# A change to a kernel

A Trainium2 kernel in Tile for eight cores. Each change is traced through the code before it is run; then its result is given, and at the end why.

## The inputs

From the reference program:

~~~python
kernel_name = 'mk_cond_seq_d2_seqx_r4_830f2a'
~~~

The reference program's inputs, by name, type and shape, before any split over the cores:

~~~text
x: bfloat16 [8, 512, 256]
cond_256: bfloat16 [8, 64]
L0_cond_attn_gamma_w: bfloat16 [256, 64]
L0_cond_attn_beta_w: bfloat16 [256, 64]
L0_cond_W_q: bfloat16 [256, 256]
L0_cond_W_k: bfloat16 [256, 256]
L0_cond_W_v: bfloat16 [256, 256]
L0_cond_W_o: bfloat16 [256, 256]
L0_cond_attn_alpha_w: bfloat16 [256, 64]
L0_cond_ffn_gamma_w: bfloat16 [256, 64]
L0_cond_ffn_beta_w: bfloat16 [256, 64]
L0_cond_gate_w: bfloat16 [1024, 256]
L0_cond_hidden_w: bfloat16 [1024, 256]
L0_cond_out_w: bfloat16 [256, 1024]
L0_cond_out_b: bfloat16 [256]
L0_cond_ffn_alpha_w: bfloat16 [256, 64]
L1_cond_norm_w: bfloat16 [256, 64]
L1_cond_up_w: bfloat16 [2048, 256]
L1_cond_down_w: bfloat16 [256, 1024]
~~~

## The kernel

This version passes the check below.

~~~python
from contextlib import ExitStack
import numpy as np
import concourse.bass as bass
import concourse.tile as tile
from concourse import mybir
from concourse.kernels.custom_comms.operand import get_peer_info
from concourse.libnrt import PhysicalAddress, logical_to_physical_core_id
from concourse.masks import make_identity
BF = mybir.dt.bfloat16
F16 = mybir.dt.float16
F32 = mybir.dt.float32
I32 = mybir.dt.int32
ALU = mybir.AluOpType
ACT = mybir.ActivationFunctionType
AX = mybir.AxisListType
ET = mybir.EngineType
P = 128
D = 256
H = 16
FF = 1024
EPS = 1e-6
SAFE = 60.0
def input_shard_spec():
    b = ("core_a", "core_b", "hbm")
    return {
        "x": (b, None, None), "cond_256": (b, None),
        "L0_cond_gate_w": (b, None), "L0_cond_hidden_w": (b, None), "L1_cond_up_w": (b, None),
        "L0_cond_out_w": (None, b), "L1_cond_down_w": (None, b),
    }
def kernel(tc, ins, outs):
    nc = tc.nc
    out = outs[0]
    PSUM = bass.MemoryType.PSUM
    hm_d = nc.inline_tensor((np.arange(P)[:, None] // 16 == np.arange(8)[None, :]).astype(np.float32))
    with (
        tc.sbuf_pool(name="cst", bufs=1) as cst,
        tc.sbuf_pool(name="wk", bufs=2) as wk,
        ExitStack() as es,
        ExitStack() as ms,
    ):
        ms.enter_context(tc.manual_schedule(engines={ET.PE, ET.Activation, ET.DVE, ET.SP, ET.Pool}))
        ybuf = cst.tile([P, 8, 4, D], BF, name="ybuf")
        gh = cst.tile([P, 8, 2, 2, P], BF, name="gh")
        od = cst.tile([P, 8, 2 * D + 2], BF, name="od")
        uT = cst.tile([P, 8, 2, D], BF, name="uT")
        cc = es.enter_context(tc.collective(replica_groups=[list(range(8))],
                                            shared_outs=[ybuf[:], gh[:], od[:], uT[:]], sems=7))
        ident = cst.tile([P, P], BF, name="ident")
        make_identity(nc, ident[:])
        warm = cst.tile([P, 4], F32, name="warm")
        nc.gpsimd.memset(warm[:], -0.5)
        def load(eng, n, shape, pat, **kw):
            t = cst.tile(shape, BF, name="n_" + n)
            eng.dma_start(t[:], ins[n].rearrange(pat, **kw))
            return t
        x_sb = cst.tile([P, 4, D], BF, name="x_sb")
        nc.sync.dma_start(x_sb[:], ins["x"][0].rearrange("(p q) d -> p q d", p=P))
        cond_names = [
            "L0_cond_attn_gamma_w", "L0_cond_attn_beta_w", "L0_cond_attn_alpha_w",
            "L0_cond_ffn_gamma_w", "L0_cond_ffn_beta_w", "L0_cond_ffn_alpha_w", "L1_cond_norm_w",
        ]
        cw = cst.tile([P, 7, 2, 64], BF, name="cw")
        tb = cst.tile([P, 64], BF, name="tb")
        hm = cst.tile([P, 8], F32, name="hm")
        wn = {}
        for i in range(2):
            nc.scalar.dma_start(cw[:, i], ins[cond_names[i]].rearrange("(c p) t -> p c t", p=P))
        nc.sync.dma_start(tb[:], ins["cond_256"][0:1, :].broadcast_to([P, 64]))
        for n in ("W_k", "W_q", "W_v"):
            wn[n] = load(nc.sync, "L0_cond_" + n, [P, 2, D], "(c p) i -> p c i", p=P)
        nc.gpsimd.dma_start(hm[:], hm_d[:, :])
        gs = load(nc.gpsimd, "L0_cond_gate_w", [P, D], "p i -> p i")
        hs = load(nc.gpsimd, "L0_cond_hidden_w", [P, D], "p i -> p i")
        os_ = load(nc.sync, "L0_cond_out_w", [P, 2, P], "(c p) i -> p c i", p=P)
        ds_ = load(nc.sync, "L1_cond_down_w", [P, 2, P], "(c p) i -> p c i", p=P)
        us = load(nc.sync, "L1_cond_up_w", [P, 2, D], "(c p) i -> p c i", p=P)
        for i in range(2, 7):
            nc.sync.dma_start(cw[:, i], ins[cond_names[i]].rearrange("(c p) t -> p c t", p=P))
        won = load(nc.sync, "L0_cond_W_o", [P, 2, D], "(c p) i -> p c i", p=P)
        outb = load(nc.sync, "L0_cond_out_b", [1, D], "(o d) -> o d", o=1)
        exps = cst.tile([P, 1], F32, name="exps")
        nc.scalar.activation(exps[:], warm[:, 0:1], ACT.Exp)
        ones_f = cst.tile([P, P], F32, name="ones_f")
        nc.vector.memset(ones_f[:], 1.0)
        ones_b = cst.tile([P, P], BF, name="ones_b")
        nc.vector.memset(ones_b[:], 1.0)
        vaug = cst.tile([P, 4, H, 17], BF, name="vaug")
        nc.vector.memset(vaug[:, :, :, 16:17], 1.0)
        wkM = cst.tile([P, 2, 2, D], BF, name="wkM")
        nc.vector.memset(wkM[:], 0.0)
        def rsqrt(dst, ss, n):
            v = wk.tile([P, n], F32, name=f"rs_v{n}")
            nc.gpsimd.tensor_scalar(v[:], ss, 1.0 / D, EPS, ALU.mult, ALU.add)
            nc.gpsimd.tensor_tensor(dst, v[:], warm[:, 0:n], ALU.pow)
        def sumsq_a(acc, src):
            j = wk.tile([P, D], BF, name="sqa")
            nc.scalar.activation(j[:], src, ACT.Square, accum_out=acc)
        def sumsq_v(acc, src):
            j = wk.tile([P, D], BF, name="sqj")
            nc.vector.scalar_tensor_tensor(j[:], src, 1.0, src, ALU.mult, ALU.mult, accum_out=acc)
        ss = cst.tile([P, 4], F32, name="ss1")
        for q in range(2):
            sumsq_v(ss[:, q : q + 1], x_sb[:, q])
        for q in range(2, 4):
            sumsq_a(ss[:, q : q + 1], x_sb[:, q])
        r1 = cst.tile([P, 4], F32, name="r1")
        rsqrt(r1[:], ss[:], 4)
        xn = cst.tile([P, 4, D], BF, name="xn")
        cv = cst.tile([P, 7, 2], F32, name="cv")
        def cond_vec(lo, hi, eng):
            n = 2 * (hi - lo)
            cprod = cst.tile([P, n, 64], F32, name=f"cprod{lo}")
            eng.tensor_tensor(
                cprod[:], cw[:, lo:hi].rearrange("p a c t -> p (a c) t"),
                tb[:].unsqueeze(1).broadcast_to([P, n, 64]), ALU.mult)
            return cprod
        def cond_red(cprod, lo, hi):
            nc.vector.tensor_reduce(cv[:, lo:hi].rearrange("p a c -> p (a c)"), cprod[:], AX.X, ALU.add)
        cond_red(cond_vec(0, 2, nc.vector), 0, 2)
        for q in range(4):
            nc.vector.tensor_scalar(xn[:, q], x_sb[:, q], r1[:, q : q + 1], None, ALU.mult)
        o_nat = cst.tile([P, 4, D], BF, name="o_nat")
        oT = cst.tile([P, 2, 512], BF, name="oT")
        hT = cst.tile([P, 2, 512], BF, name="hT")
        h2T = cst.tile([P, 2, 512], BF, name="h2T")
        h3T = cst.tile([P, 2, 512], BF, name="h3T")
        qT = cst.tile([P, 2, 512], BF, name="qT")
        kM = cst.tile([P, 2, 2, 512], BF, name="kM")
        x2 = cst.tile([P, 4, D], F32, name="x2")
        x3 = cst.tile([P, 4, D], F32, name="x3")
        yo = cst.tile([P, 4, D], BF, name="yo")
        aT = cst.tile([P, 8, 512], BF, name="aT")
        wT = {n: cst.tile([P, 2, D], BF, name="t" + n) for n in ("W_q", "W_k", "W_v")}
        woT = cst.tile([P, 2, D], BF, name="woT")
        wo_s = cst.tile([P, 2, D], BF, name="wo_s")
        dq = cst.tile([P, 8, D], F16, name="dq")
        dT = cst.tile([P, 8, D], BF, name="dT")
        owT = cst.tile([P, 8, D], BF, name="owT")
        arow = cst.tile([P, D], BF, name="arow")
        wm = cst.tile([P, 2], F32, name="wm")
        brow = cst.tile([1, D], BF, name="brow")
        def evac_v(dst, ps):
            nc.vector.tensor_copy(dst, ps)
        def evac_a(dst, ps):
            nc.scalar.copy(dst, ps)
        ident16 = cst.tile([P, P], F16, name="ident16")
        nc.gpsimd.tensor_copy(ident16[:], ident[:])
        def tr_blocks(pool, dst, srcs, evac, idn=None, dt=BF):
            ps = pool.tile([P, 8, P], dt, name="g")
            for i, s in enumerate(srcs):
                nc.tensor.transpose(ps[:, i], s, ident[:] if idn is None else idn)
            evac(dst, ps[:, 0 : len(srcs)])
        def w256(pool, src, dst, evac):
            tr_blocks(pool, dst[:].rearrange("p k (c o) -> p (k c) o", c=2),
                      [src[:, c, k * P : (k + 1) * P] for k in range(2) for c in range(2)], evac)
        def tq(q):
            return bass.ds(q * P, P)
        def td(t, q):
            return t[:].rearrange("p q d -> p (q d)")[:, bass.ds(q * D, D)]
        def tile_oT(pool, q):
            ps = pool.tile([P, 2, P], BF, name="g")
            for c in range(2):
                nc.tensor.transpose(ps[:, c], o_nat[:].rearrange("p q d -> p (q d)")[:, bass.ds(q * D + c * P, P)], ident[:])
            nc.vector.tensor_copy(oT[:, :, tq(q)], ps[:])
        def tile_wo(pool, q):
            ps = pool.tile([P, D], F32, name="g")
            for k in range(2):
                nc.tensor.matmul(ps[:], oT[:, k, tq(q)], woT[:, k], start=k == 0, stop=k == 1)
            nc.vector.tensor_tensor(td(x2, q), ps[:], td(x_sb, q), ALU.add)
        def sums(xin, q, act):
            s1 = wk.tile([P, 1], F32, name="s1q", bufs=4)
            (sumsq_a if act else sumsq_v)(s1[:], td(xin, q))
            return s1
        def rs(s1):
            r = wk.tile([P, 1], F32, name="rq", bufs=4)
            rsqrt(r[:], s1[:], 1)
            return r
        def xnorm(xin, q, r, eng):
            t = wk.tile([P, D], BF, name="xq", bufs=4)
            if eng is nc.scalar:
                nc.scalar.mul(t[:], td(xin, q), r[:])
            else:
                eng.tensor_scalar(t[:], td(xin, q), r[:], 1.0, ALU.mult, ALU.mult)
            return t
        def norm_T(t, dst, q, gi, bi, act):
            ps = psG.tile([P, 2, P], BF, name="g")
            for c in range(2):
                nc.tensor.transpose(ps[:, c], t[:, c * P : (c + 1) * P], ident[:])
            for c in range(2):
                d_ = dst[:, c, tq(q)]
                g_, b_ = cv[:, gi, c : c + 1], cv[:, bi, c : c + 1] if bi is not None else 0.0
                if act:
                    nc.scalar.activation(d_, ps[:, c], ACT.Identity, bias=b_, scale=g_)
                elif bi is None:
                    nc.vector.tensor_scalar(d_, ps[:, c], g_, None, ALU.mult)
                else:
                    nc.vector.tensor_scalar(d_, ps[:, c], g_, b_, ALU.mult, ALU.add)
        def ffn1_mm(pool, name, q, g, off=False):
            t = tq(q)
            ghf = gh[:].rearrange("p r i k o -> p (r i k o)")
            ps = pool.tile([P, 2, 2, P], F32, name=name)
            for i in range(2):
                for f in range(2):
                    for k in range(2):
                        nc.tensor.matmul(ps[:, i, f], ghf[:, bass.ds(g * 1024 + f * 512 + i * 256 + k * P, P)], h2T[:, k, t],
                                         start=k == 0, stop=k == 1)
            th = wk.tile([P, 2, P], F32, name="th")
            nc.scalar.activation(th[:], ps[:, 0], ACT.Tanh, scale=0.5)
            hb = None
            if off:
                hb = wk.tile([P, 2, P], BF, name="hb")
                nc.scalar.copy(hb[:], ps[:, 1])
            return ps, th, hb
        def ffn1_mul(pg, q, g):
            ps, th, hb = pg
            u = wk.tile([P, 2, P], BF, name="u")
            nc.vector.scalar_tensor_tensor(u[:], th[:], 1.0, ps[:, 0], ALU.add, ALU.mult)
            (nc.vector if hb is None else nc.gpsimd).tensor_tensor(
                aT[:, bass.ds(2 * g, 2), tq(q)], u[:], ps[:, 1] if hb is None else hb[:], ALU.mult)
        def ffn1_g(pool, name, q, g, off=False):
            ffn1_mul(ffn1_mm(pool, name, q, g, off), q, g)
        def out_a(pool, q):
            ps = pool.tile([P, D], F32, name="g")
            nc.tensor.matmul(ps[:], ones_b[0:1, :], brow[:], start=True, stop=False)
            for f in range(4):
                nc.tensor.matmul(ps[:], aT[:, f, tq(q)], owT[:, f], start=False, stop=False)
            return ps
        def out_b(ps, q):
            for f in range(4, 8):
                nc.tensor.matmul(ps[:], aT[:, f, tq(q)], owT[:, f], start=False, stop=f == 7)
            nc.vector.tensor_tensor(td(x3, q), ps[:], td(x2, q), ALU.add)
        def ffn1_out(pool, q):
            out_b(out_a(pool, q), q)
        with (
            tc.tile_pool(name="psS", bufs=2, space=PSUM) as psS,
            tc.tile_pool(name="psO", bufs=2, space=PSUM) as psO,
            tc.tile_pool(name="psG", bufs=2, space=PSUM) as psG,
            tc.sbuf_pool(name="pT", bufs=10) as ppT,
        ):
            def heat(n):
                dummy = psO.tile([P, P], F32, name="o")
                for _ in range(n):
                    nc.tensor.matmul(dummy[:], ident[:], ident[:], start=True, stop=True)
            heat(24)
            pw = psS.tile([P, 2, 4, 2, P], BF, name="s")
            for i, w in enumerate((wn["W_k"], wn["W_q"])):
                for k in range(2):
                    for c in range(2):
                        nc.tensor.transpose(pw[:, i, 2 * k + c, 0], w[:, c, k * P : (k + 1) * P], ident[:])
            for e in range(2):
                nc.scalar.copy(wkM[:, e].rearrange("p k (c g e d) -> p (k c) g e d", c=2, g=4, e=2)[:, :, :, e],
                               pw[:, 0, :, 0].rearrange("p a (g e d) -> p a g e d", g=4, e=2)[:, :, :, e])
            pv = psS.tile([P, 2, 4, 2, P], BF, name="s")
            for k in range(2):
                for c in range(2):
                    nc.tensor.transpose(pv[:, 0, 2 * k + c, 0], wn["W_v"][:, c, k * P : (k + 1) * P], ident[:])
            nc.vector.tensor_copy(wT["W_v"][:].rearrange("p k (c o) -> p (k c) o", c=2), pv[:, 0, :, 0])
            nc.scalar.copy(wT["W_q"][:].rearrange("p k (c o) -> p (k c) o", c=2), pw[:, 1, :, 0])
            gh_m = cst.tile([P, 4, P], BF, name="gh_m")
            od_m = cst.tile([P, 2 * D + 2], BF, name="od_m")
            up_m = cst.tile([P, 4, P], BF, name="up_m")
            def send(i, dst, src):
                inc = cc.remote_dma_broadcast_einops(dst, src, remote_sem=cc.sems[4 + i], repeat="R p f -> S p R f")
                cc.wait_inc(cc.sems[4 + i], inc, acquire=[dst])
            tr_blocks(psG, gh_m[:], [w[:, k * P : (k + 1) * P] for w in (gs, hs) for k in range(2)], evac_a)
            send(0, gh[:].rearrange("p r i k o -> p r (i k o)"), gh_m[:].rearrange("p a o -> p (a o)"))
            dsum = cst.tile([P, 1], F32, name="dsum")
            nc.vector.tensor_reduce(dsum[:], ds_[:], AX.XY, ALU.add, apply_absolute_value=True)
            nc.vector.tensor_copy(od_m[:, 2 * D : 2 * D + 1], dsum[:])
            nc.vector.tensor_tensor(od_m[:, 2 * D + 1 :], dsum[:], od_m[:, 2 * D : 2 * D + 1], ALU.subtract)
            tr_blocks(psG, od_m[:, 0 : 2 * D].rearrange("p (a o) -> p a o", a=4), [w[:, c] for w in (os_, ds_) for c in range(2)], evac_a)
            send(1, od[:], od_m[:])
            ph = [psS.tile([P, 4, P], BF, name="s"), psO.tile([P, 4, P], BF, name="o")]
            for c in range(2):
                for q in range(4):
                    nc.tensor.transpose(ph[c][:, q], xn[:, q, c * P : (c + 1) * P], ident[:])
            hT4 = hT[:].rearrange("p c (q t) -> p c q t", q=4)
            nc.scalar.activation(hT4[:, 0], ph[0][:], ACT.Identity, bias=cv[:, 1, 0:1], scale=cv[:, 0, 0:1])
            nc.vector.tensor_scalar(hT4[:, 1], ph[1][:], cv[:, 0, 1:2], cv[:, 1, 1:2], ALU.mult, ALU.add)
            heat(13)
            def q_proj(ps, c, t0, n):
                t = slice(t0, t0 + n)
                for k in range(2):
                    nc.tensor.matmul(ps, wT["W_q"][:, k, c * P : (c + 1) * P], hT[:, k, t], start=k == 0, stop=k == 1)
                nc.vector.tensor_copy(qT[:, c, t], ps)
            def k_mm(ps, c, e, t0, n):
                for k in range(2):
                    nc.tensor.matmul(ps, wkM[:, e, k, c * P : (c + 1) * P], hT[:, k, t0 : t0 + n], start=k == 0, stop=k == 1)
            def k_proj(c, e):
                ps = psG.tile([P, 512], F32, name="g")
                k_mm(ps[:], c, e, 0, 512)
                nc.vector.tensor_copy(kM[:, e, c], ps[:])
            def q_g(c, t0, n):
                q_proj(psG.tile([P, n], F32, name="g")[:], c, t0, n)
            def v_proj(g):
                ps = psG.tile([P, 2, D], F32, name="g")
                for i in range(2):
                    for k in range(2):
                        nc.tensor.matmul(ps[:, i], hT[:, k, (2 * g + i) * P : (2 * g + i + 1) * P], wT["W_v"][:, k],
                                         start=k == 0, stop=k == 1)
                nc.vector.tensor_copy(vaug[:, 2 * g : 2 * g + 2, :, 0:16], ps[:].rearrange("p a (h d) -> p a h d", h=H))
            k0 = [psG.tile([P, 256], F32, name="g") for _ in range(2)]
            for e in range(2):
                k_mm(k0[e][:], 0, e, 0, 256)
            nc.vector.tensor_copy(kM[:, 0, 0, 0:256], k0[0][:])
            nc.scalar.copy(kM[:, 1, 0, 0:256], k0[1][:])
            q_proj(psO.tile([P, P], F32, name="o")[:], 0, 0, P)
            k1 = psO.tile([P, 2, 256], F32, name="o")
            for e in range(2):
                k_mm(k1[:, e], 0, e, 256, 256)
            nc.vector.tensor_copy(kM[:, :, 0, 256:512], k1[:])
            def S_step(q, c, j0, kp):
                s = psS.tile([P, 2, 2, 2, P], F32, name="s")
                for e in range(2):
                    for kc in range(2):
                        for i in range(2):
                            r = 32 * (j0 + i)
                            k0_ = (2 * kp + kc) * P
                            nc.tensor.matmul(s[:, i, e, kc], kM[r : r + 32, e, c, k0_ : k0_ + P],
                                             qT[r : r + 32, c, q * P : (q + 1) * P], start=True, stop=True)
                pt = ppT.tile([P, 2, 2, 2, P], BF, name="pt")
                nc.scalar.activation(pt[:], s[:], ACT.Exp, scale=0.25)
                return pt
            def new_o():
                hold["o"] = psO.tile([P, 512], F32, name="o")
                hold["open"] = False
            def AV_half(q, c, j0, pts, kp):
                hold["open"] = kp == 0
                o = hold["o"][:, 0:68].rearrange("p (h d) -> p h d", h=4)
                n = 8 * kp
                for i in range(2):
                    for e in range(2):
                        for kc in range(2):
                            nc.tensor.matmul(o[:, 2 * i + e], pts[kp][:, i, e, kc],
                                             vaug[:, 2 * kp + kc, 8 * c + 2 * (j0 + i) + e], start=n == 0, stop=n == 15)
                            n += 1
                if kp == 0:
                    return
                h0 = 8 * c + 2 * j0
                rec = wk.tile([P, 4, 1], F32, name="rec")
                nc.vector.reciprocal(rec[:], o[:, :, 16:17])
                dst = o_nat[:, q, h0 * 16 : h0 * 16 + 64].rearrange("p (h d) -> p h d", h=4)
                nc.vector.tensor_tensor(dst, o[:, :, 0:16], rec[:].broadcast_to([P, 4, 16]), ALU.mult)
            def AV(st):
                AV_half(*st, 0)
                AV_half(*st, 1)
            wsum = cst.tile([P, 1], F32, name="wsum")
            def down_a():
                nc.vector.tensor_reduce(wsum[:], od[:, :, 2 * D :], AX.XY, ALU.add)
            def down_b():
                ps = psG.tile([P, 1], F32, name="g")
                nc.tensor.matmul(ps[:], ones_f[:], wsum[:], start=True, stop=True)
                nc.vector.tensor_scalar(wm[:, 0:1], ps[:], 1.0 / (D * FF), 1e-5, ALU.mult, ALU.max)
                nc.vector.reciprocal(wm[:, 1:2], wm[:, 0:1])
            def down_c(hf, op):
                t = slice(4 * hf, 4 * hf + 4)
                if op == 0:
                    nc.gpsimd.tensor_scalar(dq[:, t], od[:, t, D : 2 * D], wm[:, 1:2], 1536.0, ALU.mult, ALU.add)
                elif op == 1:
                    nc.vector.tensor_scalar(dq[:, t], dq[:, t], 1537.0, 1535.0, ALU.min, ALU.max)
                else:
                    nc.vector.tensor_scalar(dT[:, t], dq[:, t], -1536.0, None, ALU.add)
            def ow_mul(hf):
                t = slice(4 * hf, 4 * hf + 4)
                nc.gpsimd.tensor_tensor(owT[:, t], od[:, t, 0:D], arow[:].unsqueeze(1).broadcast_to([P, 4, D]), ALU.mult)
            def cond_a():
                hold["cp"] = cond_vec(2, 7, nc.gpsimd)
            def cond_b():
                cond_red(hold["cp"], 2, 7)
                nc.vector.tensor_scalar(cv[:, 6], cv[:, 6], 1.0, None, ALU.add)
                for c in range(2):
                    nc.gpsimd.tensor_scalar(wo_s[:, c], won[:, c], cv[:, 2, c : c + 1], 1.0, ALU.mult, ALU.mult)
                dg = cst.tile([P, 2, P], BF, name="dg")
                for c in range(2):
                    nc.vector.tensor_scalar(dg[:, c], ident[:], cv[:, 5, c : c + 1], None, ALU.mult)
                hold["dg"] = dg
            def alpha_row():
                ps = psG.tile([P, D], F32, name="g")
                for c in range(2):
                    nc.tensor.matmul(ps[:, c * P : (c + 1) * P], ones_b[:], hold["dg"][:, c], start=True, stop=True)
                nc.vector.tensor_scalar(arow[:], ps[:], 0.5, None, ALU.mult)
                nc.vector.scalar_tensor_tensor(brow[:], arow[0:1, :], 2.0, outb[:], ALU.mult, ALU.mult)
            def up_send():
                tr_blocks(psG, up_m[:], [us[:, a, k * P : (k + 1) * P] for k in range(2) for a in range(2)], evac_v)
                send(2, uT[:].rearrange("p r k o -> p r (k o)"), up_m[:].rearrange("p a o -> p (a o)"))
            kf = cst.tile([P, 2, 512], BF, name="kf")
            mx = cst.tile([P, 2, 2], F32, name="mx")
            def bound_p(c):
                nc.gpsimd.tensor_tensor(kf[:, c], kM[:, 0, c], kM[:, 1, c], ALU.add)
            def bound_k(c):
                nc.vector.tensor_reduce(mx[:, 1, c : c + 1], kf[:, c], AX.X, ALU.max, apply_absolute_value=True)
            def bound_q(c):
                nc.vector.tensor_reduce(mx[:, 0, c : c + 1], qT[:, c], AX.X, ALU.max, apply_absolute_value=True)
            def bound_a():
                prod = cst.tile([P, 2], F32, name="prod")
                nc.vector.tensor_tensor(prod[:], mx[:, 0], mx[:, 1], ALU.mult)
                hold["prod"] = prod
            def bound_b():
                ps = psG.tile([1, 2, 8], F32, name="g")
                for c in range(2):
                    nc.tensor.matmul(ps[:, c], hold["prod"][:, c : c + 1], hm[:], start=True, stop=True)
                bm = cst.tile([1, 1], F32, name="bm")
                nc.vector.tensor_reduce(bm[:], ps[:], AX.XY, ALU.max)
                nc.vector.tensor_scalar(flag[:], bm[:], SAFE / 0.25, None, ALU.is_gt)
            def rload():
                hold["redo"] = nc.values_load(flag[0:1, 0:1], skip_runtime_bounds_check_because="a comparison wrote 0 or 1")
            flag = cst.tile([1, 1], I32, name="flag")
            hold = {}
            def heat_g(n):
                for _ in range(n // 2):
                    nc.tensor.matmul(hold["o"][:, 256:512], ident[:], hT[:, 0, 0:256], start=not hold["open"], stop=not hold["open"])
            L = lambda f, *a: lambda: f(*a)
            def wo_n(q):
                tile_wo(psG, q)
                hold["s2", q] = sums(x2, q, False)
                hold["r2", q] = rs(hold["s2", q])
            def out_1(q):
                hold["po"] = out_a(psG, q)
            def out_n(q):
                out_b(hold["po"], q)
                hold["s3", q] = sums(x3, q, False)
                hold["r3", q] = rs(hold["s3", q])
            def x_n(key, xin, q):
                hold["x" + key, q] = xnorm(xin, q, hold["r" + key, q], nc.vector)
            def n2(q):
                norm_T(hold["x2", q], h2T, q, 3, 4, False)
            def n3(q):
                norm_T(hold["x3", q], h3T, q, 6, None, False)
            G = lambda q, g: L(ffn1_g, psG, "g", q, g)
            fill = {
                0: (0, [L(k_proj, 1, 0)], 0, [L(k_proj, 1, 1)]),
                1: (0, [L(q_g, 1, 0, 512), cond_a], 0, [L(q_g, 0, P, 384)]),
                2: (0, [L(v_proj, 0), L(bound_p, 0)], 0, [L(v_proj, 1)]),
                3: (8, [up_send], 6, [cond_b, L(bound_p, 1)]),
                4: (6, [down_a, L(bound_q, 0)], 4, [L(w256, psG, wo_s, woT, evac_v), alpha_row]),
                5: (4, [L(tile_oT, psG, 0), L(ow_mul, 0)], 4, [L(wo_n, 0), down_b, L(bound_q, 1)]),
                6: (6, [L(x_n, "2", x2, 0), L(ow_mul, 1), L(bound_k, 0)], 6, [L(n2, 0)]),
                7: (2, [G(0, 0)], 2, [G(0, 1)]),
                8: (2, [G(0, 2), L(down_c, 0, 0)], 2, [G(0, 3)]),
                9: (6, [L(tile_oT, psG, 1), L(bound_k, 1)], 2, [L(out_1, 0), L(wo_n, 1)]),
                10: (2, [L(out_n, 0), L(x_n, "2", x2, 1), bound_a], 6, [L(n2, 1), L(down_c, 1, 0)]),
                11: (2, [L(x_n, "3", x3, 0), G(1, 0)], 2, [G(1, 1), L(down_c, 0, 1)]),
                12: (2, [G(1, 2), L(n3, 0)], 2, [G(1, 3), bound_b]),
                13: (6, [L(tile_oT, psG, 2), L(down_c, 1, 1), L(down_c, 0, 2)], 2, [L(out_1, 1), L(down_c, 1, 2), L(wo_n, 2)]),
                14: (4, [L(out_n, 1), L(x_n, "2", x2, 2)], 6, [rload, L(n2, 2), L(x_n, "3", x3, 1)]),
                15: (4, [G(2, 0), L(n3, 1)], 8, []),
            }
            done = []
            for pi in range(16):
                st = (pi // 4, pi // 2 % 2, pi % 2 * 2)
                pts = []
                for kp in range(2):
                    pts.append(S_step(*st, kp))
                    whole = {(3, 0): 0, (3, 1): 1, (4, 0): 2, (4, 1): 3}.get((pi, kp))
                    if whole is not None or (pi > 4 and kp == 0):
                        new_o()
                    if pi > 2:
                        heat_g(fill[pi][2 * kp])
                    if whole is not None:
                        AV(done[whole])
                    elif pi > 4:
                        AV_half(*done[pi - 1], kp)
                    for fn in fill[pi][2 * kp + 1]:
                        fn()
                done.append((*st, pts))
            st = {}
            def f2_gate(q):
                gl = wk.tile([P, 2, 512], BF, name="gl")
                psg = psS.tile([P, 2, 512], F32, name="s")
                for n in range(2):
                    for k in range(2):
                        nc.tensor.matmul(psg[:, n], h3T[:, k, q * P : (q + 1) * P],
                                         uT[:, 4 + 2 * n : 6 + 2 * n, k], start=k == 0, stop=k == 1)
                nc.scalar.activation(gl[:], psg[:], ACT.Gelu)
                st[q] = gl
            def f2_val(q, via_act=False):
                psv = psS.tile([P, 2, 512], F32, name="s")
                f2_val_n(q, psv, 0)
                f2_val_n(q, psv, 1, via_act)
            def f2_val_n(q, psv, n, via_act=False):
                for k in range(2):
                    nc.tensor.matmul(psv[:, n], h3T[:, k, q * P : (q + 1) * P],
                                     uT[:, 2 * n : 2 * n + 2, k], start=k == 0, stop=k == 1)
                if n == 0:
                    return
                hq = wk.tile([P, 2, 512], BF, name="hq")
                st[q] = (st[q], psv, hq)
                if via_act:
                    f2_vb(q)
            def f2_vb(q):
                gl, psv, hq = st[q]
                vb = wk.tile([P, 2, 512], BF, name="vb")
                nc.scalar.copy(vb[:], psv[:])
                st[q] = (gl, vb, hq)
            def f2_mul(q, eng=nc.vector):
                gl, psv, hq = st[q]
                eng.tensor_tensor(hq[:], psv[:], gl[:], ALU.mult)
            def f2_max(q):
                hq = st[q][2]
                am = wk.tile([P, 1], F32, name="am")
                nc.vector.tensor_reduce(am[:], hq[:].rearrange("p a b -> p (a b)"), AX.X, ALU.max, apply_absolute_value=True)
                st[q] = (hq, am)
            def f2_q(q):
                hq, am = st[q]
                sc = wk.tile([P, 2], F32, name="sc")
                nc.vector.tensor_scalar(sc[:, 1:2], am[:], 1e-5, 1.0 / 127.0, ALU.max, ALU.mult)
                nc.vector.reciprocal(sc[:, 0:1], sc[:, 1:2])
                qi = wk.tile([P, 8, P], F16, name="qi")
                nc.vector.tensor_scalar(qi[:].rearrange("p a b -> p (a b)"), hq[:].rearrange("p a b -> p (a b)"),
                                        sc[:, 0:1], 1536.0, ALU.mult, ALU.add)
                dsc = wk.tile([P, 1], F32, name="dsc")
                nc.vector.tensor_tensor(dsc[:], sc[:, 1:2], wm[:, 0:1], ALU.mult)
                st[q] = (qi, dsc)
            def f2_tr(q):
                qi, dsc = st[q]
                pst = psG.tile([P, 8, P], F16, name="g")
                for f in range(8):
                    nc.tensor.transpose(pst[:, f], qi[:, f], ident16[:])
                qT2 = wk.tile([P, 8, P], BF, name="qT2")
                nc.scalar.activation(qT2[:], pst[:], ACT.Copy, bias=-1536.0)
                st[q] = (qT2, dsc)
            def f2_down(q, yo_too=True):
                qT2, dsc = st[q]
                psy = psO.tile([P, D], F32, name="o")
                for f in range(8):
                    nc.tensor.matmul(psy[:], qT2[:, f], dT[:, f], start=f == 0, stop=f == 7)
                st[q] = (psy, dsc)
                if yo_too:
                    f2_yo(q)
            def f2_yo(q):
                psy, dsc = st[q]
                nc.vector.scalar_tensor_tensor(yo[:, q], psy[:], dsc[:], x3[:, q], ALU.mult, ALU.add)
            def heat_s(n):
                dummy = psS.tile([P, 512], F32, name="s")
                for _ in range(n):
                    nc.tensor.matmul(dummy[:], ident[:], hT[:, 0], start=True, stop=True)
            new_o()
            AV(done[15])
            with tc.If(hold["redo"] != 0):
                with tc.For_i(0, 2) as c, tc.For_i(0, 2) as e, tc.For_i(0, 4) as q:
                    qs = wk.tile([P, P], BF, name="qs")
                    ks = wk.tile([P, 512], BF, name="ks")
                    nc.vector.tensor_copy(qs[:], qT[:].rearrange("p c t -> p (c t)")[:, bass.ds(c * 512 + q * P, P)])
                    nc.vector.tensor_copy(ks[:], kM[:].rearrange("p e c t -> p (e c t)")[:, bass.ds(e * 1024 + c * 512, 512)])
                    for j in range(4):
                        s = psS.tile([P, 512], F32, name="s")
                        nc.tensor.matmul(s[:], qs[32 * j : 32 * j + 32], ks[32 * j : 32 * j + 32], start=True, stop=True)
                        mr = wk.tile([P, 2], F32, name="mr")
                        nc.vector.tensor_reduce(mr[:, 0:1], s[:], AX.X, ALU.max)
                        nc.vector.tensor_scalar(mr[:, 1:2], mr[:, 0:1], -0.25, None, ALU.mult)
                        pe_ = wk.tile([P, 512], BF, name="pe_")
                        nc.scalar.activation(pe_[:], s[:], ACT.Exp, bias=mr[:, 1:2], scale=0.25)
                        pst = psG.tile([P, 4, P], BF, name="g")
                        for kc in range(4):
                            nc.tensor.transpose(pst[:, kc], pe_[:, kc * P : (kc + 1) * P], ident[:])
                        pq = wk.tile([P, 4, P], BF, name="pq")
                        nc.vector.tensor_copy(pq[:], pst[:])
                        o = psO.tile([P, 17], F32, name="o")
                        for kc in range(4):
                            nc.tensor.matmul(o[:], pq[:, kc], vaug[:].rearrange("p k h d -> p (k h d)")[
                                :, bass.ds(c * 136 + e * 17 + (kc * H + 2 * j) * 17, 17)], start=kc == 0, stop=kc == 3)
                        rec = wk.tile([P, 1], F32, name="rrec")
                        nc.vector.reciprocal(rec[:], o[:, 16:17])
                        nc.vector.tensor_scalar(o_nat[:].rearrange("p q d -> p (q d)")[
                            :, bass.ds(q * D + c * P + e * 16 + j * 32, 16)], o[:, 0:16], rec[:], None, ALU.mult)
                with tc.For_i(0, 3) as q:
                    tile_oT(psG, q)
                    tile_wo(psG, q)
                    t = xnorm(x2, q, rs(sums(x2, q, False)), nc.vector)
                    norm_T(t, h2T, q, 3, 4, False)
                    with tc.For_i(0, 4) as g:
                        ffn1_g(psG, "g", q, g)
                    ffn1_out(psG, q)
                    t = xnorm(x3, q, rs(sums(x3, q, False)), nc.vector)
                    norm_T(t, h3T, q, 6, None, False)
            heat_s(3)
            tile_oT(psG, 3)
            ffn1_g(psO, "o", 2, 1)
            tile_wo(psG, 3)
            r2 = rs(sums(x2, 3, False))
            ffn1_g(psO, "o", 2, 2)
            t2 = xnorm(x2, 3, r2, nc.vector)
            pg3 = ffn1_mm(psO, "o", 2, 3)
            nc.scalar.activation(exps[:], warm[:, 0:1], ACT.Gelu)
            f2_gate(0)
            psv0 = psS.tile([P, 2, 512], F32, name="s")
            f2_val_n(0, psv0, 0)
            norm_T(t2, h2T, 3, 3, 4, False)
            ffn1_mul(pg3, 2, 3)
            f2_val_n(0, psv0, 1)
            ffn1_g(psO, "o", 3, 0)
            ffn1_g(psG, "g", 3, 1, True)
            ffn1_g(psO, "o", 3, 2)
            ffn1_g(psG, "g", 3, 3, True)
            f2_vb(0)
            f2_gate(1)
            f2_mul(0, nc.gpsimd)
            ffn1_out(psG, 3)
            r4 = rs(sums(x3, 3, True))
            f2_val(1, True)
            ffn1_out(psG, 2)
            r3 = rs(sums(x3, 2, True))
            f2_max(0)
            t4 = xnorm(x3, 3, r4, nc.vector)
            f2_mul(1)
            norm_T(t4, h3T, 3, 6, None, True)
            t3 = xnorm(x3, 2, r3, nc.vector)
            f2_q(0)
            f2_gate(3)
            f2_tr(0)
            f2_max(1)
            norm_T(t3, h3T, 2, 6, None, True)
            f2_val(3, True)
            f2_q(1)
            f2_down(0, False)
            f2_mul(3)
            f2_gate(2)
            f2_yo(0)
            f2_tr(1)
            f2_max(3)
            f2_val(2, True)
            f2_down(1, False)
            f2_q(3)
            f2_mul(2)
            f2_tr(3)
            f2_yo(1)
            f2_max(2)
            f2_down(3, False)
            f2_q(2)
            f2_yo(3)
            heat_s(2)
            f2_tr(2)
            f2_down(2)
            ms.close()
        for arm in tc.SwitchCoreId([ET.Pool, ET.SP], n=256):
            r = arm.logical % 8
            base = arm.logical - r
            addr = [PhysicalAddress.from_phys(logical_to_physical_core_id(base + k, arm.node_id_4), node_id=arm.node_id_4)
                    for k in range(8)]
            if r == 0:
                total = sum(bin(get_peer_info(addr[k], addr[0]).peer_dma_mask).count("1") for k in range(1, 8))
                cc.wait_entry_barrier(synchronizes=[ybuf[:]])
                for q in range(4):
                    nc.sync.dma_start(out[0].rearrange("(p q) d -> p q d", p=P)[:, q], yo[:, q])
                    cc.wait_inc(cc.sems[q], total, acquire=[ybuf[:, :, q]])
                    nc.sync.dma_start(out[1:8].rearrange("b (p q) d -> p b q d", p=P)[:, :, q], ybuf[:, 1:8, q])
            else:
                peer = get_peer_info(addr[r], addr[0])
                for q in range(4):
                    cc.remote_dma(ybuf[:, r, q], yo[:, q], remote_sem=cc.sems[q], pid=peer.peer_pid, routing_id=peer.peer_routing_id,
                                  dma_engine_mask=peer.peer_dma_mask)
~~~

## The check

Each version is built for the chip and then run in the instruction-level simulator with its race detector on. The run must end, and the outputs must be finite and agree with the reference within bounds. A version can fail by a data race, a semaphore race, a deadlock, NaN or inf, wrong values, a read of memory that it has not written, or a refusal by the build. The simulator fills memory that was never written with NaN and refuses most reads of bytes that still belong to an earlier tile. Tile gives a tile its slot at its first write; tiles of one tag take their slots in the order in which the code first writes them, while other ready work may be reordered; a deadlock over slots is found when the kernel is built.

## Change 1, to the kernel above

~~~diff
--- before.py
+++ after.py
@@ -575,54 +575,56 @@
                     norm_T(t, h3T, q, 6, None, False)
             heat_s(3)
             tile_oT(psG, 3)
-            ffn1_g(psO, "o", 2, 1)
+            pg1 = ffn1_mm(psO, "o", 2, 1)
             tile_wo(psG, 3)
             r2 = rs(sums(x2, 3, False))
-            ffn1_g(psO, "o", 2, 2)
+            ffn1_mul(pg1, 2, 1)
+            pg2 = ffn1_mm(psO, "o", 2, 2)
             t2 = xnorm(x2, 3, r2, nc.vector)
-            pg3 = ffn1_mm(psO, "o", 2, 3)
             nc.scalar.activation(exps[:], warm[:, 0:1], ACT.Gelu)
             f2_gate(0)
             psv0 = psS.tile([P, 2, 512], F32, name="s")
             f2_val_n(0, psv0, 0)
             norm_T(t2, h2T, 3, 3, 4, False)
-            ffn1_mul(pg3, 2, 3)
-            f2_val_n(0, psv0, 1)
+            ffn1_mul(pg2, 2, 2)
+            ffn1_g(psO, "o", 2, 3)
             ffn1_g(psO, "o", 3, 0)
             ffn1_g(psG, "g", 3, 1, True)
+            f2_val_n(0, psv0, 1)
             ffn1_g(psO, "o", 3, 2)
             ffn1_g(psG, "g", 3, 3, True)
             f2_vb(0)
             f2_gate(1)
-            f2_mul(0, nc.gpsimd)
+            f2_mul(0)
             ffn1_out(psG, 3)
-            r4 = rs(sums(x3, 3, True))
+            r4 = rs(sums(x3, 3, False))
+            f2_max(0)
             f2_val(1, True)
-            ffn1_out(psG, 2)
+            po = out_a(psG, 2)
+            t4 = xnorm(x3, 3, r4, nc.vector)
+            norm_T(t4, h3T, 3, 6, None, True)
+            f2_mul(1)
+            out_b(po, 2)
             r3 = rs(sums(x3, 2, True))
-            f2_max(0)
-            t4 = xnorm(x3, 3, r4, nc.vector)
-            f2_mul(1)
-            norm_T(t4, h3T, 3, 6, None, True)
-            t3 = xnorm(x3, 2, r3, nc.vector)
             f2_q(0)
             f2_gate(3)
             f2_tr(0)
             f2_max(1)
+            t3 = xnorm(x3, 2, r3, nc.vector)
+            f2_val(3, True)
             norm_T(t3, h3T, 2, 6, None, True)
-            f2_val(3, True)
             f2_q(1)
+            f2_gate(2)
             f2_down(0, False)
             f2_mul(3)
-            f2_gate(2)
+            f2_val(2, True)
+            f2_max(3)
+            f2_tr(1)
+            f2_q(3)
             f2_yo(0)
-            f2_tr(1)
-            f2_max(3)
-            f2_val(2, True)
             f2_down(1, False)
-            f2_q(3)
+            f2_tr(3)
             f2_mul(2)
-            f2_tr(3)
             f2_yo(1)
             f2_max(2)
             f2_down(3, False)
~~~

### Trace

1. Hunk list, in diff order.
 a. `pg1 = ffn1_mm(psO, "o", 2, 1)` replaces `ffn1_g`; its multiply moves after `rs(sums(x2, 3, False))`. Touches psO tag "o", wk tags "th" and "u", and `aT` pairs 2 and 3 of q=2.
 b. `pg2 = ffn1_mm(psO, "o", 2, 2)` is held over `f2_gate(0)` and `norm_T(t2, ...)`; group 3 becomes a whole `ffn1_g` afterwards.
 c. `f2_val_n(0, psv0, 1)` moves behind `ffn1_g(psG, "g", 3, 1, True)`. Touches psS tag "s".
 d. `f2_mul(0)` loses `nc.gpsimd`; `r4` uses `sums(..., False)`; `f2_max(0)` moves up. Touches "hq", "am", "sqj".
 e. `ffn1_out(psG, 2)` is split into `out_a` and `out_b`, with t4, `norm_T(t4, ...)` and `f2_mul(1)` between. Touches psG tag "g".
 f. `t3` and `norm_T(t3, ...)` move later, with `f2_val(3, True)` between them.
 g. The tail is permuted: `f2_gate(2)`, `f2_val(2, True)`, `f2_max(3)`, `f2_tr(1)` and `f2_q(3)` move earlier against `f2_yo(0)`; `f2_tr(3)` moves ahead of `f2_mul(2)`.

2. Items a and b, psO. Each `[P, 2, 2, P]` F32 tile is 2 KiB, one bank, and "o" has two slots. Before it, `AV(done[15])` uses one, with its readers already issued. pg1 is read by its Tanh and by `ffn1_mul(pg1, 2, 1)` before pg2 is written. pg2 is read by `ffn1_mul(pg2, 2, 2)` before the (2,3) tile is written. At most one is held open while another drains, so "o" closes. "th" and "u" have two slots, and every `ffn1_mm` is followed by its own multiply before the next `ffn1_mm`; these close too.

3. Does every `aT` group of q=2 still exist before `out_a(psG, 2)`? Group 0 comes from `G(2, 0)` at pi 15, groups 1, 2 and 3 from pg1, pg2 and `ffn1_g(psO, "o", 2, 3)`. All precede `po = out_a(psG, 2)`. For q=3, `norm_T(t2, h2T, 3, ...)` precedes `ffn1_g(psO, "o", 3, 0)`.

4. Item c. psv0 is 4 KiB, two banks, so the two halves n=0 and n=1 lie in different banks and the `start` of one does not clear the other. "s" tiles: heat dummy, psg of gate 0, psv0. No further "s" tile is first written until `f2_gate(1)`, which follows `f2_vb(0)`, the last reader of psv0. `st[0]` becomes a triple at the n=1 call, before `f2_vb(0)` unpacks it.

5. Item d. After `f2_vb(0)`, `st[0] = (gl, vb, hq)` with vb in SBUF, so a VectorE multiply reads two SBUF inputs from partition 0, the same start quadrant. `f2_max(0)` follows it and turns `st[0]` into `(hq, am)`. `sumsq_v` is an existing helper, writing a fresh "s1q" accumulator. The operands are legal.

6. Item e. Is the open group in `po` damaged by the transposes of `norm_T(t4, ...)`? The Trainium skill's PSUM page says a transpose clears the bits of its bank, but po and the transpose tile are two live "g" tiles and so sit in different banks. No third "g" tile is written before `out_b(po, 2)`: `f2_mul(1)` writes none. The earlier `ffn1_out(psG, 3)` tile is read by its add before that. The accumulation from f=4 to f=7 therefore continues intact.

7. Item f. `f2_gate(3)` and `f2_val(3, True)` need `h3T` of q=3, written by `norm_T(t4, ...)` above. `f2_gate(2)` needs q=2, and `norm_T(t3, ...)` now stands three calls earlier. "xq" has four slots, ample for t2, t4, t3.

8. Item g by tag, two slots each, first-write order 0, 1, 3, 2.
 - "gl": gl3 needs `f2_mul(0)`, which comes earlier; gl2 needs `f2_mul(1)`, earlier.
 - "vb": vb3 needs `f2_mul(0)`; vb2 needs `f2_mul(1)`. Both are earlier.
 - "hq": hq3 at `f2_mul(3)` needs `f2_q(0)`; hq2 needs `f2_q(1)`. Both are earlier.
 - "am": am3 needs `f2_q(0)`, am2 needs `f2_q(1)`; fine.
 - "qi": qi3 at `f2_q(3)` needs `f2_tr(0)`; qi2 needs `f2_tr(1)`; fine.
 - "qT2": qT2 of 3 at `f2_tr(3)` needs `f2_down(0, False)`; that of 2 needs `f2_down(1, False)`; fine.
 - "o" for psy: psy3 needs `f2_yo(0)`, psy of 2 needs `f2_yo(1)`; both stand earlier.

9. One tag remains: "dsc", `dsc = wk.tile([P, 1], F32, name="dsc")`, with the pool's `bufs=2`. `f2_q(0)` writes dsc0 in slot 0, `f2_q(1)` writes dsc1 in slot 1, and `f2_q(3)` writes dsc3, which needs slot 0. Who reads dsc0 last? It travels through `st[0]` in `f2_tr` and `f2_down`, and `f2_yo` reads it: `scalar_tensor_tensor(yo[:, q], psy[:], dsc[:], x3[:, q], ...)`.

10. Order before the change: `f2_yo(0)`, then `f2_tr(1)`, `f2_max(3)`, `f2_val(2, True)`, `f2_down(1, False)`, `f2_q(3)`. dsc0 was released first. Order after: `f2_tr(1)`, `f2_q(3)`, `f2_yo(0)`. The write of dsc3 now stands ahead of the only reader of dsc0.

11. Are the two on one queue? `nc.vector.tensor_tensor(dsc[:], ...)` in `f2_q` and `nc.vector.scalar_tensor_tensor(yo...)` in `f2_yo` are both VectorE, whose queue is strict FIFO per the Trainium skill's PSUM page. The dsc3 write waits for slot 0; slot 0 waits for `f2_yo(0)`; `f2_yo(0)` is queued behind the dsc3 write. That is a cycle on one engine.

12. Could the order be rearranged to escape? The tail lies before `ms.close()`, under `tc.manual_schedule(engines={ET.PE, ET.Activation, ET.DVE, ET.SP, ET.Pool})`, which names DVE. A manual schedule naming that engine points to written order being issue order; its definition is not printed. Were `f2_yo(0)` free to move up, its inputs psy0, dsc0 and x3 would be ready and the cycle would vanish. That is the remaining doubt.

13. The last pair: `f2_q(2)` needs dsc1, read by `f2_yo(1)`, which stands earlier. Only dsc3 against dsc0 is inverted.

14. Weighing: data order, PSUM banks and operands close in steps 2 to 8. The inversion on "dsc" is the only fault, and under written order on VectorE it holds on every run, so the build should find a deadlock over that slot. The forecast is a deadlock, with a modest chance that the scheduler reorders around it.

Verdict before the run: it deadlocks (chance of passing: 17 in 100).

### Result

The version deadlocked.

~~~text
concourse.bass_interp.DeadlockException: Deadlock detected!
Tile dsc_1902 (needed by I-1903, InstTensorTensor from kernel.py::512) is waiting for a slot of tag 'dsc' (without tag= or offset=, a tile's tag is its name) of pool 'wk' (bufs=2); all of that tag's slots are held by dsc_1815, dsc_1857.
Tile o_1929 (needed by I-1930, InstMatmult from kernel.py::526) is waiting for a slot of tag 'o' (without tag= or offset=, a tile's tag is its name) of pool 'psO' (bufs=2); all of that tag's slots are held by o_1866, o_1905.
If the tiles on a line above must be live at the same time, raise bufs= for their tag or give some of them another tag.
Core 0, ins I-1904, InstTensorScalarPtr from kernel.py::532 deadlocked waiting for instruction I-1903, InstTensorTensor from kernel.py::512 to start in instruction I-1904
Core 0, ins I-1925, InstTensorTensor from kernel.py::497 deadlocked waiting for instruction I-1904, InstTensorScalarPtr from kernel.py::532 to start in instruction I-1925
Core 0, ins I-1926, InstTensorScalarPtr from kernel.py::532 deadlocked waiting for instruction I-1925, InstTensorTensor from kernel.py::497 to start in instruction I-1926
Core 0, ins I-1928, InstTensorReduce from kernel.py::501 deadlocked waiting for instruction I-1925, InstTensorTensor from kernel.py::497 to complete in instruction I-1928
Core 0, ins I-1928, InstTensorReduce from kernel.py::501 deadlocked waiting for instruction I-1926, InstTensorScalarPtr from kernel.py::532 to start in instruction I-1928
Core 0, ins I-1931, InstMatmult from kernel.py::526 deadlocked waiting for instruction I-1930, InstMatmult from kernel.py::526 to start in instruction I-1931
Core 0, ins I-1932, InstMatmult from kernel.py::526 deadlocked waiting for instruction I-1931, InstMatmult from kernel.py::526 to start in instruction I-1932
Core 0, ins I-1935, InstMatmult from kernel.py::526 deadlocked 
~~~

## Trying a fix

Steps 9 to 11 found it: `dsc_1902`, wanted by I-1903, is dsc3; holders `dsc_1815` and `dsc_1857` are dsc0 and dsc1; I-1904 is `f2_yo(0)`. The `o_1929` line follows from it. A repair must release dsc0 before `f2_q(3)`.

~~~diff
--- before.py
+++ after.py
@@ -621,6 +621,6 @@
             f2_max(3)
             f2_tr(1)
+            f2_yo(0)
             f2_q(3)
-            f2_yo(0)
             f2_down(1, False)
             f2_tr(3)
~~~

`f2_yo(0)` needs only psy0, dsc0 and x3, all produced by earlier calls, so it frees one "dsc" slot and one "o" slot before dsc3 and psy3 are written. For q=2, `f2_yo(1)` already precedes `f2_q(2)`. No tile or byte is added. A recount of "gl", "vb", "hq", "am", "qi", "qT2", "g" and "s" finds each old reader earlier than its slot's next write. A hidden second fault remains a small risk. Chance of passing: 93 in 100.

The patched version passed the check.

The run confirms that two "dsc" slots suffice once `f2_yo(0)` stands before `f2_q(3)`, and that no second fault lay behind it; the patched version was not run on a chip. The patch cures the fault. It gives up one inversion of the change and keeps its other moves. The sentence that a repair "must release dsc0 before `f2_q(3)`" is too strict: a third buffer for `dsc` would be another place to mend.

## Why change 1 failed

A tile takes its slot at its first write, tiles of one tag in written order, and the slot is free only after the last use of the tile that held it, here its last reader. The check's text gives the first half and the message bears out the second. Before the change, `f2_yo(0)` stood ahead of `f2_q(3)`, the third write of `dsc`, so two slots sufficed.

On a chip. The build stops while the instructions are being ordered, so no program exists and nothing reaches a chip.

The trace in hindsight. The forecast was right. Steps 9 to 11 decided it: slot 0 of `dsc`, its late reader, one vector queue. The result settles step 12's doubt, which rested on the unprinted definition of `manual_schedule`: `f2_yo(0)` did not move up. The patched version, which differs in that one order, passed.

Step 1 is false: `f2_gate(2)` is listed among calls that "move earlier against `f2_yo(0)`", but it already stood before `f2_yo(0)`; it moved ahead of `f2_down(0, False)` and `f2_mul(3)`. Step 7 is false: `norm_T(t3, ...)` "now stands three calls earlier"; it is two, with only `f2_q(1)` between. Step 9 is false: "One tag remains" leaves out `sc`, also two slots, which closes because each `sc` is last read inside its own `f2_q`; it also leaves out the tail's "s" and "g" tiles, which no step counts and which close because each that is read is evacuated inside the call that fills it.

To carry over. When calls under a manual schedule are reordered, check every tag, small scalars carried through a later call included. No reader of the tile to be replaced may be queued behind the first write that reuses its slot, or wait, through any engine, for something queued behind that write. Otherwise the tag needs another slot, or some of its tiles another tag.
